# A change to a kernel

A Trainium2 kernel in raw Bass. Each change is traced through the code before it is run; then its result is given, and at the end why.

## The inputs

From the reference program:

~~~python
kernel_name = 'mk_flamingo_gated_d1_seqx_r8_9073a9'
~~~

The reference program's inputs, by name, type and shape:

~~~text
x: float32 [32, 64, 512]
ctx_4096: float32 [32, 64, 512]
g_xattn: float32 [1]
g_ffn: float32 [1]
L0_xattn_Wq: float32 [4096, 512]
L0_xattn_Wk: float32 [1024, 512]
L0_xattn_Wv: float32 [1024, 512]
L0_xattn_Wd: float32 [512, 4096]
L0_ffn_gate_w: float32 [1792, 512]
L0_ffn_gate_su: float32 [1792, 4]
L0_ffn_gate_sv: float32 [4, 512]
L0_ffn_up_w: float32 [1792, 512]
L0_ffn_up_su: float32 [1792, 4]
L0_ffn_up_sv: float32 [4, 512]
L0_ffn_down_w: float32 [512, 1792]
L0_ffn_down_su: float32 [512, 4]
L0_ffn_down_sv: float32 [4, 1792]
~~~

## The kernel

This version passes the check below. Parts that the changes do not touch are left out, as marked.

~~~python
from contextlib import ExitStack
import concourse.bass as bass
from concourse import mybir
F32 = mybir.dt.float32
F32R = mybir.dt.float32r
ALU = mybir.AluOpType
ACT = mybir.ActivationFunctionType
AX = mybir.AxisListType
P = 128
B, S, D = 32, 64, 512
T = B * S
TT = T // P
KC = D // P
HKV, G, DK = 8, 4, 128
C = 256
NCH = T // C
CB = C // S
CT = C // P
NU = HKV * NCH
I = 1792
NJ = I // P
NP = 3 * NJ
R = 4
# ... lines 24 to 26 left out
NB = 2
BT = T // (2 * NB)
NHP = HKV * G // 2
NV, NK = NCH, HKV // 2
Q0 = NV + NK
NQ = Q0 + NB * NHP
NW = NQ - NV
NF = NB * NJ
# ... lines 35 to 37 left out
def flamingo(nc, es, x, ctx_t, g_xattn, g_ffn, w1, wq, wd, wf, sf_l, sf_r, out):
    base = 16512
    def at(kib, name, shape, dt=F32):
        return nc.alloc_sbuf_tensor_at(name, shape, dt, offset=base + int(kib * 1024))
    def sem(name):
        return es.enter_context(nc.semaphore(name))
    def f32(ap):
        return ap.bitcast(F32)
    kd = nc.dram_tensor("k_scratch", [HKV, NCH, P, C], F32).ap()
    vd = nc.dram_tensor("v_scratch", [HKV, NCH, P, CT, DK], F32).ap()
    qd = nc.dram_tensor("q_scratch", [HKV, NCH, P, 2, CB, 2, S], F32).ap()
    ed = nc.dram_tensor("ffn_eff_scratch", [NP, P, D], F32).ap()
    ident = at(0, "ident", [P, P])
    mask2 = at(0.5, "mask2", [P, 2, S])
    mask = at(1, "mask", [P, S])
    tg = at(1.25, "tg", [P, 2])
# ... lines 54 to 61 left out
    row_max = at(1.53125, "row_max", [P, CB * G // 2])
    row_sum = at(1.5625, "row_sum", [P, CB * G // 2])
    row_inv = at(1.59375, "row_inv", [P, CB * G // 2])
# ... lines 65 to 87 left out
    v_st = [at(177, "v_st0", [P, HKV, CT, DK]), at(185, "v_st1", [P, HKV, CT, DK])]
    kq = [at(177, "kq0", [P, 2, 4, C]), at(185, "kq1", [P, 2, 4, C])]
    q_st = [at(177, "q_st0", [P, 4, CB, 2, S]), at(185, "q_st1", [P, 4, CB, 2, S])]
# ... lines 91 to 100 left out
    q_sb = [at(3, "q_sb0", [P, 2, CB, 2, S]), at(7, "q_sb1", [P, 2, CB, 2, S])]
    X = at(23, "X", [P, TT, D])
    wd_raw = at(55, "wd_raw", [P, G, D])
    wd_hi = [at(63, "wd_hi0", [P, G, D], F32R), at(147, "wd_hi1", [P, G, D], F32R)]
    wd_lo = [at(71, "wd_lo0", [P, G, D], F32R), at(155, "wd_lo1", [P, G, D], F32R)]
    k_sb = [at(11, "k_sb0", [P, C]), at(12, "k_sb1", [P, C])]
    v_sb = [at(13, "v_sb0", [P, CT, DK]), at(14, "v_sb1", [P, CT, DK])]
    prob = [at(15, "prob0", [P, CB * G // 2, S]), at(203, "prob1", [P, CB * G // 2, S])]
    pt = [at(17, "pt0", [P, CT, G * S]), at(205, "pt1", [P, CT, G * S])]
    o_hi = [at(163, "o_hi0", [P, G, C], F32R), at(171, "o_hi1", [P, G, C], F32R)]
    o_lo = [at(167, "o_lo0", [P, G, C], F32R), at(19, "o_lo1", [P, G, C], F32R),
            at(135, "o_lo2", [P, G, C], F32R)]
# ... lines 113 to 126 left out
    f1 = at(11, "f1", [P, BT])
    f5 = at(13, "f5", [P, BT])
    ft1 = at(15, "ft1", [P, BT])
    ft2 = at(17, "ft2", [P, BT])
    bank = [es.enter_context(nc.psum_tensor(f"bank{i}", [P, 512], F32)) for i in range(8)]
# ... lines 132 to 150 left out
    g_t2, g_fs, g_fw, g_dn, g_c22 = sem("g_t2"), sem("g_fs"), sem("g_fw"), sem("g_dn"), sem("g_c22")
# ... lines 152 to 157 left out
    p_yf, p_xt2 = sem("p_yf"), sem("p_xt2")
    a_c0, a_chi, a_k, a_w1, a_tanh = sem("a_c0"), sem("a_chi"), sem("a_k"), sem("a_w1"), sem("a_tanh")
    a_xt, a_xhi, a_wa, a_s1, a_s5, a_c11 = (sem("a_xt"), sem("a_xhi"), sem("a_wa"), sem("a_s1"), sem("a_s5"),
                                            sem("a_c11"))
    a_lr, a_wd, a_exp, a_pt, a_o, a_xt2 = (sem("a_lr"), sem("a_wd"), sem("a_exp"), sem("a_pt"), sem("a_o"),
                                           sem("a_xt2"))
    a_st = sem("a_st")
    a_x2hi, a_fw, a_dn, a_f1, a_f5, a_silu, a_d = (sem("a_x2hi"), sem("a_fw"), sem("a_dn"), sem("a_f1"),
                                                   sem("a_f5"), sem("a_silu"), sem("a_d"))
    v_const, v_wk = sem("v_const"), sem("v_wk")
    v_bn, v_ln, v_eps, v_xn, v_xlo = sem("v_bn"), sem("v_ln"), sem("v_eps"), sem("v_xn"), sem("v_xlo")
    v_t1, v_t2, v_c22, v_c21, v_c12 = sem("v_t1"), sem("v_t2"), sem("v_c22"), sem("v_c21"), sem("v_c12")
    v_lr, v_e = sem("v_lr"), sem("v_e")
# ... lines 171 to 176 stand in the diff
    E_GAP = (NV - 1, NV)
    E_AT = {q: m for m, q in enumerate(q for q in range(NQ) if q not in E_GAP)}
    E_MOVE = E_AT[NV + 1]
    STATS = {q: m for m, q in enumerate((0, 3, 5, 7, 11, 15, 19, 23))}
    APPLY, COLUMNS, X_SPLIT = ({q + n: m for q, m in STATS.items()} for n in range(1, 4))
    WD_FIRST = range(NQ - 8, NQ - 4)
    WV_ORDER = (0, 4, 3, 2, 1, 5, 6)
    def c_load(j):
        return j + 3 if j else 0
    def c_buffer(i):
# ... lines 187 to 203 left out
    def split(q, ap):
        if q < Q0:
            return ap.rearrange("p (n c) -> p n c", n=4)
        return ap.rearrange("p (n c s) -> p n c s", n=4, c=2)
    NWD = NU // 4
    def second(u):
        return u % (NU // 2) // 4, 4 * (u // (NU // 2)) + u % 4
    def o_buffer(u):
        return 2 if u == 1 else u % 2
    def last_unit(m):
        return NU // 2 * (m // 4) + NU // 2 - 4 + m % 4
    NPAIR = NU // 2
    def output_bank(u, t):
        return t if u < NU - 2 else 4 + 2 * (u - NU + 2) + t
    def score_bank(u):
        return 6 if u < 2 else 6 + u % 2
    def prob_bank(u):
        return 7 if u == 0 else 2 + u % 2
    def value_bank(u):
        return 6 if u == NU - 1 else 2 if u % 2 else 4
    WD_STEP = {2 * k + 1 + n: (k + 1, (2 * n, 2 * n + 1)) for k in range(NWD - 1) for n in range(2)}
    ROWS1 = {18 + 3 * m: m for m in range(4)}
    COLUMNS1, SPLIT1 = ({p + n: m for p, m in ROWS1.items()} for n in range(1, 3))
    ROWS2 = {0: 4, 3: 5, 6: 6, 9: 7}
    COLUMNS2 = {2: 4, 5: 5, 8: 6, 12: 7}
# ... lines 229 to 234 stand in the diff
    @block.sync
    def _(sp):
        def load_c(i):
            if 3 <= i < 6:
                sp.wait_ge(a_chi, i - 1)
                sp.wait_ge(c_split, i - 2)
            if i >= 6:
                sp.wait_ge(g_cl, 3 * (i - 4))
            sp.dma_start(c_buffer(i)[:, :, :], ctx_t[LOADS[i]]).then_inc(d_c[i % 2], 16)
        def store_k(c):
# ... lines 245 to 256 left out
        def load_w(w):
# ... lines 258 to 260 left out
            elif w < 4:
# ... lines 262 to 304 left out
        def load_wd(k):
            if k:
                sp.wait_ge(g_wd, 4 * k)
            sp.dma_start(wd_raw[:, :, :], wd[k % HKV].rearrange("p (e d) -> p e d", e=G)).then_inc(d_wd, 16)
        def load_q_k(u):
            g, c = second(u)
            last = (c // 4) * NHP + 2 * g + 1
            if u >= 2:
                sp.wait_ge(p_st, u - 1)
            for n in (last - 1, last):
# ... lines 315 to 318 left out
        def load_v(u):
# ... lines 320 to 322 left out
            sp.dma_start(v_sb[u % 2][:, :, :], vd[g, c]).then_inc(d_v[u % 2], 16)
# ... lines 324 to 364 left out
        for q in range(NQ):
            quad_dmas(q)
            if q == NQ - 3:
                load_wd(1)
            if q == NQ - 1:
# ... lines 370 to 377 left out
            if q in range(Q0 + NHP + 1, Q0 + NHP + 5):
                n = q - Q0 - NHP - 1
                sp.dma_start(X[:, 4 * n:4 * n + 4, :], x[4 * n:4 * n + 4].rearrange("n p d -> p n d")).then_inc(d_X, 16)
# ... lines 381 to 400 left out
        for i in range(NU):
            if 4 <= i + 2 < NU:
                load_q_k(i + 2)
            if 3 <= i + 1 < NU:
# ... lines 405 to 407 left out
            if i == NU - 8:
                sp.wait_ge(d_eo, 16 * NP)
                for n in range(2):
                    sp.wait_ge(d_qo[n], 16 * NB * NHP // 2)
                load_f(0)
                load_down(0)
        for n in range(1, NF):
            load_f(n)
            if n >= 2:
                load_down(n - 1)
            if n == NJ + 2:
                sp.wait_ge(v_yf, 8 * NJ)
# ... lines 420 to 426 stand in the diff
    @block.tensor
    def _(pe):
        def three_pass(to, pairs, start=True, stop=True, onto=False):
            n = 0
            for (ah, al), (bh, bl) in pairs:
                for a, b in ((ah, bh), (ah, bl), (al, bh)):
                    last = pe.matmul(to, a, b, start=(start and n == 0), stop=(stop and n == 3 * len(pairs) - 1),
                                     skip_group_check=onto)
                    n += 1
            return last
        def keys(c):
# ... lines 438 to 441 left out
            for h in range(HKV):
# ... lines 443 to 449 left out
                if c == 0 and h == 0:
# ... lines 451 to 453 left out
                    last = three_pass(to, pairs[2:], start=False)
                else:
                    last = three_pass(to, pairs)
                if h % 2:
                    last.then_inc(p_k, 1)
        def columns(m):
            for p in range(2):
# ... lines 461 to 463 left out
                for k in range(KC):
                    last = pe.transpose(bank[4 + p][:, k * P:(k + 1) * P], x_st[:, p, k * P:(k + 1) * P], ident[:, :])
                last.then_inc(p_xt, 1)
# ... lines 467 to 477 left out
        def product(q, n, to, a, b, onto=False):
# ... lines 479 to 489 left out
        def quad(q):
# ... lines 491 to 505 left out
            if q >= NQ - 2:
                score_transposes(q - NQ + 2)
            if q == NQ - 1:
                weighted_values(0)
            if q:
                pe.wait_ge(v_t2, q)
# ... lines 512 to 524 left out
            pe.wait_ge(v_t1, q + 1)
            product(q, 7, 1, 5, 5, onto=True)
            if q in E_AT:
                effective(E_AT[q])
            pe.wait_ge(a_s5, q + 1)
            product(q, 3, 2, 6, 2, onto=True)
        def scores(u):
            pe.wait_ge(d_q[u % 2], 16 * (u // 2 + 1))
            pe.wait_ge(d_k[u % 2], 16 * (u // 2 + 1))
            if u == 3:
                pe.wait_ge(v_e, NP)
                pe.wait_ge(a_pt, 1)
            elif u:
                pe.wait_ge(v_add, u if u < 3 else u - 1)
            for t in range(CT):
                for b in range(2):
                    cb = 2 * t + b
                    last = pe.matmul(bank[score_bank(u)][b * S:(b + 1) * S, t * 256:(t + 1) * 256],
                                     k_sb[u % 2][:, cb * S:(cb + 1) * S],
                                     q_sb[u % 2][:, :, cb, :, :].rearrange("p a e s -> p a (e s)"),
                                     start=True, stop=True)
            last.then_inc(p_st, 1)
        def score_transposes(u):
            pe.wait_ge(a_st, u + 1)
            for n in range(4):
                last = pe.transpose(bank[score_bank(u)][:, n * P:(n + 1) * P],
                                    prob[u % 2][:, 2 * n:2 * n + 2, :].rearrange("p b k -> p (b k)"), ident[:, :])
            last.then_inc(p_s, 1)
        def prob_transposes(u):
# ... lines 554 to 556 left out
            elif u == 1:
                pe.wait_ge(v_c21, NQ)
            else:
                pe.wait_ge(v_o, 2 * (u - u % 2))
                if u // 2 in COLUMNS1:
                    pe.wait_ge(a_xt2, 2 * COLUMNS1[u // 2] + 2)
            for t in range(CT):
                for ep in range(2):
                    last = pe.transpose(bank[prob_bank(u)][:, (2 * t + ep) * P:(2 * t + ep + 1) * P],
                                        prob[u % 2][:, 4 * t + 2 * ep:4 * t + 2 * ep + 2, :].rearrange("p b k -> p (b k)"),
                                        ident[:, :])
            last.then_inc(p_pt, 1)
        def weighted_values(u):
            pe.wait_ge(a_pt, u + 1)
            pe.wait_ge(d_v[u % 2], 16 * (u // 2 + 1))
            if u == 0:
                pe.wait_ge(a_xt, 16)
            elif u == 1:
                pe.wait_ge(v_c12, NQ)
                pe.wait_ge(v_c21, NQ)
            elif u == NU - 1:
# ... lines 578 to 596 stand in the diff
                pe.wait_ge(a_c11, NQ)
                pe.wait_ge(v_t2, NQ)
            three_pass(bank[output_bank(u, t)][:, :],
                       [((o_hi[ob][:, e, t * P:(t + 1) * P], o_lo[o_buffer(u)][:, e, t * P:(t + 1) * P]),
                         (wd_hi[par][:, e, :], wd_lo[par][:, e, :])) for e in range(G)]).then_inc(p_y, 1)
        def columns2(m, banks):
            for p in range(2):
                pe.wait_ge(g_xn, 2 * m + p + 1)
                for k in range(KC):
                    last = pe.transpose(bank[banks[p]][:, k * P:(k + 1) * P], xn2[:, p, k * P:(k + 1) * P], ident[:, :])
                last.then_inc(p_xt2, 1)
        for q in range(NQ):
            if q == NQ - 2:
                scores(0)
            if q == NQ - 1:
                prob_transposes(0)
                scores(1)
            quad(q)
        prob_transposes(1)
        for p in range(1, NPAIR):
            u = 2 * p
            scores(u)
            scores(u + 1)
            if p > 1:
                weighted_values(u - 2)
            weighted_values(u - 1)
            score_transposes(u)
            score_transposes(u + 1)
            output(u - 2, 0)
            output(u - 2, 1)
            if p in COLUMNS1:
                pe.wait_ge(v_o, 2 * u)
                columns2(COLUMNS1[p], (2, 3))
            output(u - 1, 0)
            output(u - 1, 1)
            prob_transposes(u)
            prob_transposes(u + 1)
        def ffn_product(n, number, to, a, b, onto=False):
            blk = n // NJ
            lo = x2_lo_last[:, :, 0] if blk == 1 and b == 6 else x2_lo[blk][:, :, b]
            three_pass(bank[to][:, :].rearrange("p (s t) -> p s t", s=4),
                       [((wf_hi[:, a, k, :], wf_lo[:, a, k, :]), (x2_hi[blk][:, :, b, k, :], lo[:, :, k, :]))
                        for k in range(2)], start=not onto, onto=onto).then_inc(p_f[number], 1)
        def gate_up(n):
            if n % NJ == 0:
                pe.wait_ge(a_x2hi, 4 * (n // NJ + 1))
                pe.wait_ge(v_x2lo, 4 if n == 0 else 12)
            pe.wait_ge(a_fw, 3 * n + 1)
            pe.wait_ge(g_fw, 3 * n + 1)
            if n:
                pe.wait_ge(v_d, 2 * n - 1)
            else:
                pe.wait_ge(v_y, 2 * (NU - 2) - 1)
# ... lines 650 to 652 left out
            if n:
                pe.wait_ge(v_f2, n)
            else:
                pe.wait_ge(v_y, 2 * (NU - 2))
# ... lines 657 to 659 left out
            else:
                weighted_values(NU - 2)
                weighted_values(NU - 1)
            ffn_product(n, 5, 2, 3, 3)
            if n:
                pe.wait_ge(v_f21, n)
            if n in COLUMNS2:
                pe.wait_ge(v_yf, 8 * (n - 1))
# ... lines 668 to 672 left out
            ffn_product(n, 7, 1, 5, 5, onto=True)
            pe.wait_ge(a_f5, n + 1)
            ffn_product(n, 3, 2, 6, 2, onto=True)
        def down(n):
            pe.wait_ge(a_dn, n + 1)
            pe.wait_ge(g_dn, n + 1)
            b = d_buffer(n)
            if n + 1 in COLUMNS2:
                pe.wait_ge(a_xt2, 2 * COLUMNS2[n + 1] + 2)
            for k in range(8):
# ... lines 683 to 693 stand in the diff
        gate_up(0)
        for u in (NU - 2, NU - 1):
            for t in range(2):
                output(u, t)
        gate_up(1)
        down(0)
        for n in range(2, NF):
            gate_up(n)
            down(n - 1)
        down(NF - 1)
    @block.scalar
    def _(a):
        def chi(c):
# ... lines 707 to 709 left out
            a.activation(c_hi[c % 2][:, :, :], c_buffer(c)[:, :, :], ACT.Copy).then_inc(a_chi, 1)
        def wv_hi_of(n):
# ... lines 712 to 719 left out
            a.activation(wv_hi[:, k, :, :], raw, ACT.Copy).then_inc(a_wvh, 1)
        def keys_out(c):
            for n in range(4):
# ... lines 723 to 725 left out
                a.activation(k_st[:, 2 * n:2 * n + 2, :], bank[n % 2][:, :].rearrange("p (h t) -> p h t", h=2),
                             ACT.Copy).then_inc(a_k, 1)
                if 1 <= c <= 2 and 4 * (c - 1) + n < 7:
                    wv_hi_of(4 * (c - 1) + n)
        def c_combinations(j):
# ... lines 731 to 744 left out
            a.activation(cc[:, s, 0, 0:2, :, :].rearrange("p n k t -> p (n k) t"), raw[:, :, :P],
                         ACT.Copy).then_inc(a_ch, 1)
            a.activation(cc[:, s, 0, 2, :, :], raw[:, 2:, P:], ACT.Copy).then_inc(a_ch, 1)
            a.activation(cc[:, s, 0, 3:7, :, :], ct[:, :, :, :], ACT.Copy).then_inc(a_ch, 1)
        def apply1(m):
            a.wait_ge(g_nm, m + 1)
            for p in range(2):
                a.activation(x_st[:, p, :], x_st[:, p, :], ACT.Identity, bias=shift[:, p:p + 1],
                             scale=rstd[:, p:p + 1]).then_inc(a_xn, 1)
        def x_columns(m):
# ... lines 755 to 757 left out
            a.activation(xb[:, 1:3, :, :], bank[4][:, :].rearrange("p (n k t) -> p n k t", n=2, k=2),
                         ACT.Copy).then_inc(a_xt, 1)
            a.wait_ge(p_xt, 2 * m + 2)
            a.activation(xb[:, 0:4:3, :, :], bank[5][:, :].rearrange("p (n k t) -> p n k t", n=2, k=2),
                         ACT.Copy).then_inc(a_xt, 1)
        def x_hi(m):
# ... lines 764 to 770 left out
            a.activation(xc[m // 4][:, m % 4, 0, :, :, :], xb[:, 1:8, :, :], ACT.Copy).then_inc(a_xhi, 1)
        def left_hi(w):
# ... lines 773 to 776 left out
            elif w == 1:
# ... lines 778 to 780 left out
            a.activation(wa_hi[p][:, 0:2, :, :].rearrange("p n k d -> p (n k d)"), raw[:, 0, :],
                         ACT.Copy).then_inc(a_wa, 1)
            a.activation(wa_hi[p][:, 2, :, :].rearrange("p k d -> p (k d)"), raw[:, 1, D // 2:],
                         ACT.Copy).then_inc(a_wa, 1)
            a.wait_ge(g_s, 4 * (w + 1))
            a.activation(wa_hi[p][:, 3:7, :, :], sums[:, :, :, :], ACT.Copy).then_inc(a_wa, 1)
        def lr_hi(m):
# ... lines 788 to 790 left out
            a.activation(el[:, :], el_raw[m >= E_MOVE][:, :], ACT.Copy).then_inc(a_lr, 1)
            a.activation(er[:, :], er_raw[m >= E_MOVE][:, :], ACT.Copy).then_inc(a_lr, 1)
        def quad(q):
            w = q - NV
            if q == NQ - 1:
                probs_out(0)
            if q >= NQ - 2:
                scores_out(q - NQ + 2)
            if -1 <= w < NW - 1 and q < NQ - 1:
                left_hi(w + 1)
            a.wait_ge(p_p[1], q + 1)
            if q:
                a.wait_ge(v_t2, q)
            a.activation(s1[:, :], bank[0][:, :], ACT.Copy).then_inc(a_s1, 1)
# ... lines 805 to 811 left out
            a.activation(s5[:, :], bank[2][:, :], ACT.Copy).then_inc(a_s5, 1)
            if q + 2 < NCH:
                c_combinations(q + 2)
            if q == NQ - 1:
                out_hi(0)
            if q >= NQ - 2:
                exponentials(q - NQ + 2)
# ... lines 819 to 829 left out
            a.activation(result(q, 0, 0), split(q, bank[0][:, :]), ACT.Copy).then_inc(a_c11, 1)
            if q in APPLY:
                apply1(APPLY[q])
        def output_hi(k, e):
            if e == 0:
                a.wait_ge(d_wd, 16 * (k + 1))
                if k >= 2:
                    a.wait_ge(p_y, 8 * (k - 1))
                if k == 1:
                    a.wait_ge(p_p[3], NQ)
                    a.wait_ge(v_e, NP)
            a.activation(wd_hi[k % 2][:, e, :], wd_raw[:, e, :], ACT.Copy).then_inc(a_wd, 1)
        def scores_out(u):
# ... lines 843 to 845 left out
            elif u == 1:
# ... lines 847 to 849 left out
            a.activation(prob[u % 2][:, :, :].rearrange("p n k -> p (n k)"), bank[score_bank(u)][:, :],
                         ACT.Copy).then_inc(a_st, 1)
        def exponentials(u):
            a.wait_ge(v_sub, u + 1)
            a.activation(prob[u % 2][:, :, :], prob[u % 2][:, :, :], ACT.Exp, scale=SCALE).then_inc(a_exp, 1)
        def probs_out(u):
            a.wait_ge(p_pt, u + 1)
            if u >= 2:
                a.wait_ge(p_o, u - 1)
            a.activation(pt[u % 2][:, :, :].rearrange("p t k -> p (t k)"), bank[prob_bank(u)][:, :],
                         ACT.Copy).then_inc(a_pt, 1)
        def out_hi(u):
# ... lines 862 to 870 stand in the diff
            if m:
                a.wait_ge(v_x2lo, m if m <= 4 else 2 * m - 4)
            a.activation(xb2[:, 1:3, :, :], bank[banks[0]][:, :].rearrange("p (n k t) -> p n k t", n=2, k=2),
                         ACT.Copy).then_inc(a_xt2, 1)
            a.wait_ge(p_xt2, 2 * m + 2)
            a.activation(xb2[:, 0:4:3, :, :], bank[banks[1]][:, :].rearrange("p (n k t) -> p n k t", n=2, k=2),
                         ACT.Copy).then_inc(a_xt2, 1)
        def x2_hi_of(m):
            blk, s = m // 4, m % 4
            if m < 4:
# ... lines 881 to 883 left out
            if m == 4:
                a.wait_ge(p_y, 2 * NU)
            if m == 7:
                a.wait_ge(p_yf, 8 * 12)
            a.activation(x2_hi[blk][:, s].rearrange("p n k t -> p (n k) t"),
                         xb2[:, 1:8, :, :].rearrange("p n k t -> p (n k) t"), ACT.Copy).then_inc(a_x2hi, 1)
        def gate_up_hi(n, part):
            if part == 0:
# ... lines 892 to 894 left out
                a.activation(wf_hi[:, 0:2, :, :].rearrange("p n k d -> p (n k d)"), f_raw[:, 0, :],
                             ACT.Copy).then_inc(a_fw, 1)
            if part == 1:
                if n:
                    a.wait_ge(p_f[4], n)
                a.activation(wf_hi[:, 2, :, :].rearrange("p k d -> p (k d)"), f_raw[:, 1, D // 2:],
                             ACT.Copy).then_inc(a_fw, 1)
            if part == 2:
# ... lines 903 to 905 left out
                a.activation(wf_hi[:, 3:7, :, :], fs[:, :, :, :], ACT.Copy).then_inc(a_fw, 1)
        def down_hi(n):
            a.wait_ge(d_dn, 16 * (n + 1))
            if 0 < n < NF - 1:
                a.wait_ge(p_yf, 8 * n)
            a.activation(dn_hi[n == NF - 1][:, :], dn_raw[:, :], ACT.Copy).then_inc(a_dn, 1)
        def d_hi_of(n, half):
            a.wait_ge(v_m, 2 * n + half + 1)
            if n >= 2:
                a.wait_ge(p_yf, 8 * (n - 1))
# ... lines 916 to 921 stand in the diff
                a.wait_ge(v_m, 2 * n - 1)
            a.activation(f1[:, :], bank[0][:, :], ACT.Copy).then_inc(a_f1, 1)
            if n == 0:
                out_hi(NU - 2)
                out_hi(NU - 1)
            if n in COLUMNS2:
                x2_columns(COLUMNS2[n], (4, 5))
            a.wait_ge(p_f[5], n + 1)
            if n:
                a.wait_ge(v_m, 2 * n)
            a.activation(f5[:, :], bank[2][:, :], ACT.Copy).then_inc(a_f5, 1)
            if n == NF - 1:
                down_hi(n)
            a.wait_ge(p_f[2], n + 1)
            a.activation(bank[0][:, :], bank[0][:, :], ACT.Silu).then_inc(a_silu, 1)
            if n + 1 < NF:
                gate_up_hi(n + 1, 0)
                gate_up_hi(n + 1, 1)
            d_hi_of(n, 0)
            if n + 1 < NF:
# ... lines 942 to 948 stand in the diff
                down_hi(n)
        a.wait_ge(d_c0, 16)
        a.activation(c_hi[0][:, :2, :], c_first[:, :2, :], ACT.Copy).then_inc(a_c0, 1)
        for n in range(HKV):
            if n == 1:
                a.wait_ge(d_c1, 16)
                a.activation(c_hi[0][:, 2:, :], c_first[:, 2:, :], ACT.Copy).then_inc(a_chi, 1)
            a.wait_ge(d_w1[n // 2 + 1 if n else 0], 16)
            a.activation(wk_hi[:, n, :, :].rearrange("p k d -> p (k d)"), wk_raw[:, n, :], ACT.Copy).then_inc(a_w1, 1)
        chi(1)
# ... lines 959 to 962 left out
        a.activation(tg[:, :], graw[:, :], ACT.Tanh).then_inc(a_tanh, 1)
# ... lines 964 to 968 left out
        for q in range(NQ):
            quad(q)
            if q in WD_FIRST:
                if q == WD_FIRST[0]:
                    a.wait_ge(p_p[3], Q0 + NHP)
                output_hi(0, q - WD_FIRST[0])
        for p in range(1, NPAIR):
            u = 2 * p
            if p > 1:
                probs_out(u - 2)
            probs_out(u - 1)
            scores_out(u)
            scores_out(u + 1)
# ... lines 982 to 997 stand in the diff
        probs_out(NU - 2)
        probs_out(NU - 1)
        for n in range(NF):
            ffn(n)
    @block.vector
    def _(v):
        def c0_lo(half):
            part = slice(2 * half, 2 * half + 2)
            v.wait_ge(a_chi if half else a_c0, 1)
            v.tensor_tensor(c_lo[0][:, part, :], c_first[:, part, :], f32(c_hi[0][:, part, :]),
                            ALU.subtract).then_inc(v_c1 if half else v_c0, 1)
        def wv_sums():
# ... lines 1010 to 1014 left out
            v.tensor_tensor(wvs[:, 0], a21, a22, ALU.add).then_inc(v_ws, 1)
# ... lines 1016 to 1026 left out
        def ln_bn(rows):
            for p in range(2):
                v.bn_stats(bn[:, p, :], rows(p)).then_inc(v_bn, 1)
        def ln_moments(n):
# ... lines 1031 to 1036 left out
            v.tensor_scalar(veps[:, :], moments[:, :, 1], EPS, None, ALU.add).then_inc(v_eps, 1)
            if n < 8:
                v.tensor_scalar(neg_mean[:, :], moments[:, :, 0], -1.0, None, ALU.mult).then_inc(v_nm, 1)
# ... lines 1040 to 1046 left out
        def lr_lo(m):
            v.wait_ge(a_lr, 2 * (m + 1))
            n = m >= E_MOVE
            for to, raw, part in ((el, el_raw[n], slice(64, 96)), (er, er_raw[n], slice(32, 64))):
                v.tensor_tensor(to[part, :], raw[part, :], f32(to[part, :]), ALU.subtract).then_inc(v_lr, 1)
        def effective(m):
# ... lines 1053 to 1056 left out
            v.tensor_tensor(e_eff[:, :], bank[7][:, :], e_raw[m >= E_MOVE][:, :], ALU.mult).then_inc(v_e, 1)
        def quad(q):
# ... lines 1059 to 1063 left out
            v.tensor_tensor(t1[:, :], bank[1][:, :], s1[:, :], ALU.add).then_inc(v_t1, 1)
# ... lines 1065 to 1068 left out
            if q == NQ - 1:
                out_lo(0)
            if q >= NQ - 2:
                normalised(q - NQ + 2)
# ... lines 1073 to 1075 left out
            v.tensor_tensor(t2[:, :], bank[1][:, :], s1[:, :], ALU.add).then_inc(v_t2, 1)
            if q >= NQ - 2:
                effective(E_AT[q])
            v.wait_ge(v_t2, q + 1)
# ... lines 1080 to 1088 left out
            v.tensor_tensor(result(q, 1, 1), split(q, t2[:, :]), split(q, s5[:, :]), ALU.add).then_inc(v_c22, 1)
# ... lines 1090 to 1093 left out
            v.tensor_tensor(result(q, 0, 1), split(q, bank[2][:, :]), split(q, t1[:, :]), ALU.add).then_inc(v_c12, 1)
            if q in E_AT and q < NQ - 2:
# ... lines 1096 to 1100 left out
        rows = [P, CB * G // 2, S]
        def masked_minus_max(u):
            v.wait_ge(p_s, u + 1)
            v.tensor_tensor(prob[u % 2][:, :, :], bank[score_bank(u)][:, :].rearrange("p (n k) -> p n k", k=S),
                            mask[:, :].rearrange("p (o k) -> p o k", o=1).broadcast_to(rows), ALU.add
                            ).then_inc(v_add, 1)
            v.wait_ge(v_add, u + 1)
            v.tensor_reduce(row_max[:, :], prob[u % 2][:, :, :], AX.X, ALU.max).then_inc(v_max, 1)
            v.wait_ge(v_max, u + 1)
            v.tensor_tensor(prob[u % 2][:, :, :], prob[u % 2][:, :, :],
                            row_max[:, :].rearrange("p (n o) -> p n o", o=1).broadcast_to(rows),
                            ALU.subtract).then_inc(v_sub, 1)
        def normalised(u):
            v.wait_ge(a_exp, u + 1)
            v.tensor_reduce(row_sum[:, :], prob[u % 2][:, :, :], AX.X, ALU.add).then_inc(v_sum, 1)
            v.wait_ge(v_sum, u + 1)
            v.reciprocal(row_inv[:, :], row_sum[:, :]).then_inc(v_inv, 1)
            v.wait_ge(v_inv, u + 1)
            v.tensor_tensor(prob[u % 2][:, :, :], prob[u % 2][:, :, :],
                            row_inv[:, :].rearrange("p (n o) -> p n o", o=1).broadcast_to(rows),
                            ALU.mult).then_inc(v_p, 1)
        def out_lo(u):
            if u >= 2:
# ... lines 1124 to 1134 stand in the diff
            if u == 0 and t == 0:
                v.wait_ge(d_X, 64)
            to = X[:, CT * second(u)[1] + t, :]
            v.scalar_tensor_tensor(to, bank[output_bank(u, t)][:, :], tg[:, 0:1], to, ALU.mult, ALU.add).then_inc(v_y, 1)
        def stats2(m):
            v.wait_ge(v_y, 2 * last_unit(m) + 2)
            if m:
                v.wait_ge(g_xn, 2 * m)
            ln_bn(lambda p: X[:, 2 * m + p, :])
        def x2_sums(m):
            n = 4 * (m - 4)
# ... lines 1146 to 1152 left out
        def x2_lo_of(m, last=False):
            blk, s = m // 4, m % 4
            v.wait_ge(a_x2hi, m + 1)
            for to, part in ([(x2_lo[0], slice(0, 7))] if blk == 0 else
                             [(x2_lo_last, slice(6, 7))] if last else [(x2_lo[1], slice(0, 6))]):
# ... lines 1158 to 1161 left out
        def ffn_sums(n):
            v.wait_ge(p_f[6], n + 1)
            v.wait_ge(a_f1, n + 1)
            if n:
                v.wait_ge(v_f12, n)
            v.tensor_tensor(ft1[:, :], bank[1][:, :], f1[:, :], ALU.add).then_inc(v_f1, 1)
        def gated(n):
            v.wait_ge(p_f[7], n + 1)
            if n:
                v.wait_ge(g_c22, n)
            v.tensor_tensor(ft2[:, :], bank[1][:, :], f1[:, :], ALU.add).then_inc(v_f2, 1)
            v.wait_ge(v_f2, n + 1)
            v.tensor_tensor(f1[:, :], ft2[:, :], bank[3][:, :], ALU.subtract).then_inc(v_f21, 1)
            v.wait_ge(v_f21, n + 1)
            v.wait_ge(a_silu, 2 * n + 1)
            v.tensor_tensor(bank[0][:, :], bank[0][:, :], f1[:, :], ALU.mult).then_inc(v_m, 1)
            if n:
                add_ffn(n - 1, (0,))
            v.wait_ge(p_f[3], n + 1)
            v.tensor_tensor(bank[2][:, :], bank[2][:, :], ft1[:, :], ALU.add).then_inc(v_f12, 1)
        def d_lo_of(n, half):
            v.wait_ge(a_d, 2 * n + half + 1)
            if n >= 2:
                v.wait_ge(p_yf, 8 * (n - 1))
            v.tensor_tensor(d_lo[d_buffer(n)][:, half, :], bank[2 * half][:, :], f32(d_hi[d_buffer(n)][:, half, :]),
                            ALU.subtract).then_inc(v_d, 1)
        def gated_second(n):
            v.wait_ge(a_silu, 2 * n + 2)
            v.wait_ge(g_c22, n + 1)
            v.tensor_tensor(bank[2][:, :], bank[2][:, :], f5[:, :], ALU.mult).then_inc(v_m, 1)
# ... lines 1192 to 1199 stand in the diff
        c0_lo(0)
        for n in range(HKV):
            if n == 1:
                c0_lo(1)
            v.wait_ge(a_w1, n + 1)
            v.tensor_tensor(wk_lo[:, n, :, :].rearrange("p k d -> p (k d)"), wk_raw[:, n, :],
                            f32(wk_hi[:, n, :, :]).rearrange("p k d -> p (k d)"), ALU.subtract).then_inc(v_wk, 1)
        wv_sums()
        for n in range(7):
            wv_lo_of(n)
        for q in range(NQ):
            if q >= NQ - 2:
                masked_minus_max(q - NQ + 2)
            quad(q)
        v.wait_ge(a_tanh, 1)
        for p in range(1, NPAIR):
            u = 2 * p
            if p > 1:
                add_to_x(u - 3, 1)
                out_lo(u - 2)
            masked_minus_max(u)
            out_lo(u - 1)
            add_to_x(u - 2, 0)
            masked_minus_max(u + 1)
            add_to_x(u - 2, 1)
            normalised(u)
            normalised(u + 1)
            add_to_x(u - 1, 0)
            if p in SPLIT1:
                x2_lo_of(SPLIT1[p])
            if p in ROWS1:
                stats2(ROWS1[p])
                ln_moments(8 + ROWS1[p])
        add_to_x(NU - 3, 1)
        for n in range(NF):
            ffn_sums(n)
            if n == 0:
                out_lo(NU - 2)
                out_lo(NU - 1)
            if n - 1 in COLUMNS2:
                x2_lo_of(COLUMNS2[n - 1], last=True)
            if n - 1 in ROWS2:
                ln_moments(8 + ROWS2[n - 1])
            if n in COLUMNS2:
                x2_sums(COLUMNS2[n])
            gated(n)
            if n:
                add_ffn(n - 1, (1, 2, 3))
                d_lo_of(n, 0)
# ... lines 1249 to 1255 stand in the diff
                d_lo_of(0, 1)
                for u in (NU - 2, NU - 1):
                    for k in range(2):
                        add_to_x(u, k)
            if n in COLUMNS2:
                x2_lo_of(COLUMNS2[n])
            if n in ROWS2:
                stats2(ROWS2[n])
        add_ffn(NF - 1, range(8))
    @block.gpsimd
    def _(g):
# ... lines 1267 to 1272 left out
        g.affine_select(out=mask2[:, :, :], in_=mask2[:, :, :], compare_op=ALU.is_ge, fill=MASKED, base=0,
                        pattern=[[-S, 2], [-1, S]], channel_multiplier=1).then_inc(g_const, 2)
# ... lines 1275 to 1305 left out
        def ln_pow(n):
# ... lines 1307 to 1310 left out
            if n < 8:
                g.wait_ge(g_pow, n + 1)
                g.wait_ge(v_nm, n + 1)
                g.tensor_tensor(shift[:, :], neg_mean[:, :], rstd[:, :], ALU.mult).then_inc(g_nm, 1)
# ... lines 1315 to 1322 left out
        def left_sums(w):
# ... lines 1324 to 1334 left out
            g.tensor_tensor(to[0], a21, a22, ALU.add).then_inc(g_s, 1)
# ... lines 1336 to 1340 left out
        def left_lo(w):
            p, raw, sums = w % 2, w_raw[w_buffer(w)], ws[w_buffer(w)]
            raws = (raw[:, 0, :], raw[:, 1, D // 2:], sums[:, :, :, :].rearrange("p n k d -> p (n k d)"))
            for n, (part, raw) in enumerate(zip((slice(0, 2), slice(2, 3), slice(3, 7)), raws)):
# ... lines 1345 to 1352 left out
        def apply2(m):
# ... lines 1354 to 1356 left out
            for p in range(2):
                g.tensor_scalar(xn2[:, p, :], X[:, 2 * m + p, :], moments[:, p, 0:1], rstd[:, p:p + 1], ALU.subtract,
                                ALU.mult).then_inc(g_xn, 1)
# ... lines 1360 to 1367 left out
        def ffn_left_sums(n):
# ... lines 1369 to 1375 left out
            g.tensor_tensor(to[0], a21, a22, ALU.add).then_inc(g_fs, 1)
# ... lines 1377 to 1381 left out
        def ffn_left_lo(n, part):
            g.wait_ge(a_fw, 3 * n + part + 1)
            cols, raw = ((slice(0, 2), f_raw[:, 0, :]), (slice(2, 3), f_raw[:, 1, D // 2:]),
                         (slice(3, 7), fs[:, :, :, :].rearrange("p n k d -> p (n k d)")))[part]
# ... lines 1386 to 1388 left out
        def down_lo(n):
            g.wait_ge(a_dn, n + 1)
            g.tensor_tensor(dn_lo[n == NF - 1][:, :], dn_raw[:, :], f32(dn_hi[n == NF - 1][:, :]),
                            ALU.subtract).then_inc(g_dn, 1)
        def second_up(n):
            g.wait_ge(v_f2, n + 1)
            g.wait_ge(a_f5, n + 1)
            g.tensor_tensor(f5[:, :], ft2[:, :], f5[:, :], ALU.add).then_inc(g_c22, 1)
        def ffn(n):
            if n + 1 < NF:
                ffn_left_sums(n + 1)
                ffn_left_lo(n + 1, 0)
            if n == NF - 1:
                down_lo(n)
            if n:
                second_up(n)
            if n + 1 < NF:
                ffn_left_lo(n + 1, 1)
                ffn_left_lo(n + 1, 2)
            if n == 0:
                second_up(n)
            if n - 1 in ROWS2:
                ln_pow(8 + ROWS2[n - 1])
# ... lines 1412 to 1417 stand in the diff
        c_combinations_lo(0)
        c_lo_of(3)
        c_sums(1)
        c_combinations_lo(1)
        for q in range(NQ):
            w = q - NV
            if q + 2 < NCH:
                c_sums(q + 2)
                c_combinations_lo(q + 2)
            if 0 <= w + 1 < NW:
# ... lines 1428 to 1436 left out
        for p in range(1, NPAIR):
            if p in WD_STEP:
                k, heads = WD_STEP[p]
                for e in heads:
                    output_lo(k, e)
            if p in COLUMNS1:
                x2_sums(COLUMNS1[p])
            if p in ROWS1:
                ln_pow(8 + ROWS1[p])
                apply2(ROWS1[p])
            if p == F_FIRST:
                ffn_left_sums(0)
                for part in range(3):
# ... lines 1450 to 1455 stand in the diff
    from concourse.bass_utils import run_bass_kernel_spmd
    a = {k: np.asarray(v) for k, v in inputs.items()}
    K4 = lambda w: w.reshape(KC, P, -1)
    wk = K4(a["L0_xattn_Wk"].T).reshape(KC, P, HKV, DK).transpose(2, 1, 0, 3).reshape(HKV, P, D)
    wv = K4(a["L0_xattn_Wv"].T).reshape(KC, P, 2, 512).transpose(2, 0, 1, 3).reshape(2 * KC, P, 512)
    wq = K4(a["L0_xattn_Wq"].T).reshape(KC, P, HKV, G, DK).transpose(2, 1, 3, 0, 4).reshape(HKV, P, G * D)
    wd = a["L0_xattn_Wd"].T.reshape(HKV, G, DK, D).transpose(0, 2, 1, 3).reshape(HKV, P, G * D)
    ctx = a["ctx_4096"].reshape(NCH, C, KC, P).transpose(0, 3, 2, 1)
    up = [K4(a[f"L0_ffn_{n}_w"].T).reshape(KC, P, NJ, P).transpose(2, 1, 0, 3).reshape(NJ, P, D) for n in ("gate", "up")]
    down = a["L0_ffn_down_w"].T.reshape(NJ, P, D)
# ... lines 1466 to 1468 left out
    for n, name in enumerate(("gate", "up", "down")):
        for s in range(KC):
            rows = slice(R * s, R * s + R)
# ... lines 1472 to 1474 left out
            left[:, n, :, rows] = l[:, None]
            right[:, n, :, rows, s] = r[:, None]
# ... lines 1477 to 1487 left out
    return r.results[0]["out"].reshape(B, S, D)
~~~

## The check

Each version is built for the chip and then run in the instruction-level simulator with its race detector on. The run must end, and the outputs must be finite and agree with the reference within bounds. A version can fail by a data race, a semaphore race, a deadlock, NaN or inf, wrong values, a read of memory that it has not written, or a refusal by the build. The simulator fills memory that was never written with NaN and refuses most reads of bytes that still belong to an earlier tile.

## Change 1, to the kernel above

~~~diff
--- before.py
+++ after.py
@@ -171,6 +171,7 @@
     v_add, v_max, v_sub, v_sum, v_inv, v_p = (sem("v_add"), sem("v_max"), sem("v_sub"), sem("v_sum"),
                                               sem("v_inv"), sem("v_p"))
     v_o, v_y, v_x2s, v_x2lo = sem("v_o"), sem("v_y"), sem("v_x2s"), sem("v_x2lo")
+    a_yf, g_yf = sem("a_yf"), sem("g_yf")
     v_f1, v_f2, v_f21, v_f12, v_m, v_d, v_yf = (sem("v_f1"), sem("v_f2"), sem("v_f21"), sem("v_f12"), sem("v_m"),
                                                 sem("v_d"), sem("v_yf"))
     LOADS = [0, 1, 2, 3, *range(1, NCH)]
@@ -229,6 +230,8 @@
     F_FIRST = NPAIR - 2
     def d_buffer(n):
         return 0 if n % 2 == 0 else 1 if n < 13 else 2
+    def down_bank(n, k):
+        return 4 + k % 4 if n < NF - 1 else (0, 1, 3, 4, 2, 5, 6, 7)[k]
     def ffn_tile(n, k):
         return 2 * (4 * (n // NJ) + k % 4) + k // 4
     block = es.enter_context(nc.Block())
@@ -420,7 +423,7 @@
                 sp.dma_start(out[:TT // 2].rearrange("n p d -> p n d"), X[:, :TT // 2, :]).then_inc(d_out, 16)
         load_down(NF - 1)
         for k in range(8):
-            sp.wait_ge(v_yf, 8 * (NF - 1) + k + 1)
+            sp.wait_ge(v_yf, 8 * (NF - 1) - 3 + k + 1)
             t = ffn_tile(NF - 1, k)
             sp.dma_start(out[t], X[:, t, :]).then_inc(d_out, 16)
         sp.wait_ge(d_out, 16 * 9)
@@ -578,19 +581,18 @@
                 pe.wait_ge(v_add, NU)
             else:
                 pe.wait_ge(v_o, 2 * u - 2)
-            for t in range(CT):
-                for b in range(2):
-                    rows = slice(b * S, (b + 1) * S)
-                    last = pe.matmul(bank[value_bank(u) + b][:, t * 256:(t + 1) * 256], v_sb[u % 2][rows, t, :],
-                                     pt[u % 2][rows, t, :], start=True, stop=True)
+            for t, b in ((0, 0), (1, 1), (0, 1), (1, 0)):
+                rows = slice(b * S, (b + 1) * S)
+                last = pe.matmul(bank[value_bank(u) + t][:, b * 256:(b + 1) * 256], v_sb[u % 2][rows, t, :],
+                                 pt[u % 2][rows, t, :], start=True, stop=True)
             last.then_inc(p_o, 1)
         def output(u, t):
             par, ob = (u // 4) % 2, u % 2
             if t == 0:
-                pe.wait_ge(a_o, 2 * u + 2)
-                pe.wait_ge(v_o, 2 * u + 2)
                 pe.wait_ge(g_wd, 4 * (u // 4) + 4)
                 pe.wait_ge(a_wd, 4 * (u // 4) + 4)
+            pe.wait_ge(a_o, 2 * u + t + 1)
+            pe.wait_ge(v_o, 2 * u + t + 1)
             if 0 < u < NU - 2:
                 pe.wait_ge(v_y, 2 * u + t - 1)
             elif u == 0:
@@ -683,11 +685,20 @@
                 half, cols = k // 4, slice(k % 4 * P, (k % 4 + 1) * P)
                 if k % 4 == 0:
                     pe.wait_ge(v_d, 2 * n + half + 1)
-                if 8 * n + k >= 4:
+                if n == NF - 1:
+                    if k == 1:
+                        pe.wait_ge(v_f2, NF)
+                    elif k == 2:
+                        pe.wait_ge(v_f21, NF)
+                    elif k == 3:
+                        pe.wait_ge(v_yf, 8 * n - 3)
+                    elif k >= 5:
+                        pe.wait_ge(a_yf, k - 4)
+                elif 8 * n + k >= 4:
                     pe.wait_ge(v_yf, 8 * n + k - 3)
                 else:
                     pe.wait_ge(v_y, 2 * (NU - 2) + k + 1)
-                to = bank[4 + k % 4][:, :]
+                to = bank[down_bank(n, k)][:, :]
                 pe.matmul(to, d_hi[b][:, half, cols], dn_hi[n == NF - 1][:, :], start=True, stop=False)
                 pe.matmul(to, d_hi[b][:, half, cols], dn_lo[n == NF - 1][:, :], start=False, stop=False)
                 pe.matmul(to, d_lo[b][:, half, cols], dn_hi[n == NF - 1][:, :], start=False, stop=True).then_inc(p_yf, 1)
@@ -862,9 +873,9 @@
             a.wait_ge(p_o, u + 1)
             if u >= 2:
                 a.wait_ge(p_y, 2 * u - 2)
-            for b in range(2):
-                a.activation(o_hi[u % 2][:, :, :].rearrange("p e (t b s) -> p b t e s", t=CT, b=2)[:, b],
-                             bank[value_bank(u) + b][:, :].rearrange("p (t e s) -> p t e s", t=CT, e=G),
+            for t in range(CT):
+                a.activation(o_hi[u % 2][:, :, :].rearrange("p e (t b s) -> p t b e s", t=CT, b=2)[:, t],
+                             bank[value_bank(u) + t][:, :].rearrange("p (b e s) -> p b e s", b=2, e=G),
                              ACT.Copy).then_inc(a_o, 1)
         def x2_columns(m, banks):
             a.wait_ge(p_xt2, 2 * m + 1)
@@ -916,6 +927,18 @@
             if n == 13:
                 a.wait_ge(v_x2lo, 12)
             a.activation(d_hi[d_buffer(n)][:, half, :], bank[2 * half][:, :], ACT.Copy).then_inc(a_d, 1)
+        def scaled(k):
+            n = NF - 2
+            a.wait_ge(p_yf, 8 * n + k + 1)
+            if k == 5:
+                a.wait_ge(v_m, 2 * NF - 1)
+            elif k == 6:
+                a.wait_ge(v_f12, NF)
+            else:
+                a.wait_ge(g_c22, NF)
+                a.wait_ge(v_f21, NF)
+            a.activation((f1, ft1, ft2)[k - 5][:, :], bank[down_bank(n, k)][:, :], ACT.Copy,
+                         scale=tg[:, 1:2]).then_inc(a_yf, 1)
         def ffn(n):
             a.wait_ge(p_f[1], n + 1)
             if n:
@@ -942,7 +965,12 @@
                 gate_up_hi(n + 1, 2)
             a.wait_ge(v_f12, n + 1)
             a.activation(bank[2][:, :], bank[2][:, :], ACT.Silu).then_inc(a_silu, 1)
+            if n == NF - 1:
+                scaled(5)
+                scaled(6)
             d_hi_of(n, 1)
+            if n == NF - 1:
+                scaled(7)
             if n in COLUMNS2:
                 x2_hi_of(COLUMNS2[n])
             if n < NF - 1:
@@ -982,16 +1010,16 @@
             if p > 1:
                 out_hi(u - 2)
             out_hi(u - 1)
+            if p in WD_STEP:
+                k, heads = WD_STEP[p]
+                for e in heads:
+                    output_hi(k, e)
             exponentials(u)
             exponentials(u + 1)
             if p in COLUMNS1:
                 x2_columns(COLUMNS1[p], (2, 3))
             if p in SPLIT1:
                 x2_hi_of(SPLIT1[p])
-            if p in WD_STEP:
-                k, heads = WD_STEP[p]
-                for e in heads:
-                    output_hi(k, e)
             if p == F_FIRST:
                 for part in range(3):
                     gate_up_hi(0, part)
@@ -1124,11 +1152,11 @@
                 v.wait_ge(p_y, 2 * u - 2)
             if u == 3:
                 v.wait_ge(d_eo, 16 * NP)
-            for b in range(2):
-                v.wait_ge(a_o, 2 * u + b + 1)
-                lo, hi = (o[:, :, :].rearrange("p e (t b s) -> p b t e s", t=CT, b=2)[:, b]
+            for t in range(CT):
+                v.wait_ge(a_o, 2 * u + t + 1)
+                lo, hi = (o[:, :, :].rearrange("p e (t b s) -> p t b e s", t=CT, b=2)[:, t]
                           for o in (o_lo[o_buffer(u)], o_hi[u % 2]))
-                v.tensor_tensor(lo, bank[value_bank(u) + b][:, :].rearrange("p (t e s) -> p t e s", t=CT, e=G), f32(hi),
+                v.tensor_tensor(lo, bank[value_bank(u) + t][:, :].rearrange("p (b e s) -> p b e s", b=2, e=G), f32(hi),
                                 ALU.subtract).then_inc(v_o, 1)
         def add_to_x(u, t):
             v.wait_ge(p_y, 2 * u + t + 1)
@@ -1192,8 +1220,10 @@
         def add_ffn(n, tiles):
             for k in tiles:
                 v.wait_ge(p_yf, 8 * n + k + 1)
+                if n == NF - 1 and k >= 5:
+                    v.wait_ge(g_yf, k - 4)
                 to = X[:, ffn_tile(n, k), :]
-                v.scalar_tensor_tensor(to, bank[4 + k % 4][:, :], tg[:, 1:2], to, ALU.mult, ALU.add).then_inc(v_yf, 1)
+                v.scalar_tensor_tensor(to, bank[down_bank(n, k)][:, :], tg[:, 1:2], to, ALU.mult, ALU.add).then_inc(v_yf, 1)
         v.wait_ge(g_const, 6)
         for n in range(2):
             v.tensor_copy(mask[n * S:(n + 1) * S, :], mask2[n * S:(n + 1) * S, n, :]).then_inc(v_const, 1)
@@ -1249,7 +1279,8 @@
                 gated_second(n)
                 add_ffn(n - 1, (4,))
                 d_lo_of(n, 1)
-                add_ffn(n - 1, (5, 6, 7))
+                if n < NF - 1:
+                    add_ffn(n - 1, (5, 6, 7))
             else:
                 d_lo_of(0, 0)
                 gated_second(0)
@@ -1412,6 +1443,10 @@
                 apply2(ROWS2[n - 1])
             if n < NF - 1:
                 down_lo(n)
+        def add_scaled(k):
+            to = X[:, ffn_tile(NF - 2, k), :]
+            g.wait_ge(a_yf, k - 4)
+            g.tensor_tensor(to, to, (f1, ft1, ft2)[k - 5][:, :], ALU.add).then_inc(g_yf, 1)
         c_sums(0)
         c_lo_of(1)
         c_lo_of(2)
@@ -1450,6 +1485,8 @@
                     ffn_left_lo(0, part)
         for n in range(NF):
             ffn(n)
+        for k in range(5, 8):
+            add_scaled(k)
 def kernel(**inputs):
     import numpy as np
     import concourse.bacc as bacc
~~~

### Trace

1. Hunks in order.
- Semaphores `a_yf`, `g_yf` are added.
- `down_bank(n, k)` is added: `4 + k % 4`, or (0,1,3,4,2,5,6,7) for n = NF-1.
- SP: the last eight stores wait on `v_yf` three lower.
- PE `weighted_values`: banks are indexed by t, columns by b, in the order (0,0),(1,1),(0,1),(1,0). `output`: waits are per t.
- PE `down`: new waits for the last n, with `down_bank`.
- ACT `out_hi`: per-t views. `scaled(k)` is added, writing f1/ft1/ft2 from banks 5, 6, 7. It is called in `ffn(NF-1)`.
- ACT: the WD_STEP block moves before `exponentials`.
- DVE `out_lo`: per-t views. `add_ffn`: a `g_yf` wait and `down_bank`. Tiles 5, 6, 7 of n = NF-2 are dropped.
- GpSimd: `add_scaled(k)` is added after the loop.

2. Constants: T=2048, NCH=8, NU=64, NV=8, NK=4, NHP=16, Q0=12, NQ=44, NP=42, NF=28, BT=512. E_AT has 44-2=42 entries, equal to NP.

3. Is the new PV layout consistent? The matmul writes `bank[value_bank(u) + t][:, b * 256:(b + 1) * 256]`, 256 = e·s columns. The readers use `"p (b e s) -> p b e s"` on the same bank, and destination `"p e (t b s) -> p t b e s"[:, t]` is [P, b, e, s]. `output(u, t)` reads `o_hi[ob][:, e, t * P:(t + 1) * P]`, exactly the t half. Three free dims per operand, fp32, and 512 columns per bank are legal. Values agree with the old ones.

4. Are the per-t waits sufficient? ACT increments a_o after half t, so 2u+t+1 covers halves up to t; v_o likewise. For u=0: 1 then 2; u=31: 63 then 64; u=63: 127 then 128. The banks written: u<62 uses banks 0 and 1, for 0<u<62 still under v_y. u=62 writes bank 4+t and its value bank is also 4+t. Can output(62,0) overwrite half 1? Half 0 lives in bank 4, read by ACT (a_o 125) and DVE (v_o 125); half 1 is in bank 5 and waits for 126. u=63 uses 6+t for both. This closes; the old by-b layout would not have allowed it.

5. Does the PV order put two row tiles into one bank at once? K is 64 rows, so b selects the row tile. The old code tied bank to b; now bank A gets row tile 0 in matmul 1 and row tile 64 in matmul 3. The Trainium skill's PSUM page says two TensorE writes from different row tiles into one bank × quadrant collide when simultaneous. The TensorE page says matmuls start and end in program order. Matmul 2 (row 64, bank B) runs beside matmul 1; matmul 3 uses the same row tile as matmul 2, so it streams after matmul 2 has streamed, and matmul 2 started after matmul 1 with equal length 256. So 1 and 3 do not stream together. Matmul 4 (row 0, bank B) follows 3, hence follows 2's stream. The pairs running together, 1/2 and 3/4, are on different banks. No semaphore stands between 1 and 3, so this rests on queue behaviour; a detector that demands a wait would object. A remaining risk. `start=True` clears bits only, and nothing here accumulates, so values hold.

6. Other users of the value banks: prob_transposes(2p) waits v_o 4p, all halves through unit 2p-1; weighted_values(u) waits v_o 2u-2, all of unit u-2. Whole-unit counts are unchanged by the swap.

7. Can the moved `output_hi` block ACT? At p=3 (u=6) it waits `p_y` 8 for k=2: outputs 0..3, the last of them issued by PE at p=2. These need a_o 8 (ACT at p=2) and v_o 8 and v_y 6 (DVE before `normalised` at p=2). In general p=2k-1 waits for outputs through 4k-5 = u-3, from step p-1. At p=23 PE step 22 holds columns2(1), whose g_xn comes from step 21. At p=1 it waits p_p[3] 44, v_e 42 and d_wd 32; none needs exponentials(2). Waits for heads 2 and 3: none. The SP placement of later load_wd calls is left out. No printed cycle appears; g_wd 4k comes from output_lo(k-1) at step 2k-2.

8. v_yf totals. Adds through n=25 give 208; n=26 adds only 0..4, giving 213 = 8·27-3. The last eight give 214..221. SP waits 216-3+k+1 = 214..221, matching. down(26) k=7 waits 212, reachable. No other wait above 213 is printed except those adjusted.

9. down(27) by bank.
- k=0 bank 0: v_d 55 means d_lo half 0 read it, after a_d 55.
- k=1 bank 1: v_f2 28, the last read of bank 1, after ffn_sums.
- k=2 bank 3: v_f21 28, the subtraction that reads it.
- k=3 bank 4: v_yf 213, add 4 of n=26 done.
- k=4 bank 2: v_d 56.
- k=5,6,7 banks 5,6,7: a_yf 1,2,3, after the ACT reads. DVE's earlier reads of those banks were waited for by down(26).
DVE reads through the same `down_bank`.

10. Are f1, ft1, ft2 free for `scaled`? f1: v_m 55 is gated(27)'s multiply, its last reader. ft1: v_f12 28, the addition reading it. ft2: v_f21 28 and g_c22 28 cover DVE and second_up. Each is [P, 512], as is X's tile. The scale `tg[:, 1:2]` was written by ACT itself; is that same-engine read ordered? DVE waits `a_tanh` 1 before the pairs and ACT later waits v_m 55, so completion is covered.

11. Is there a cycle at the tail? scaled(5) waits p_yf 214, down(26) k=5, which needs v_yf 210 (DVE add 1, after gated(27)), and of ACT's counts gated(27) itself waits only for the earlier Silu on bank 0. scaled(6) needs v_yf 211 and scaled(7) 212, all before DVE's d_lo_of(27,0). DVE then waits a_d 55, already issued. d_lo_of(27,1) needs a_d 56, after scaled(6), which does not need it. gated_second has its a_silu 56 before scaled(5). The chain runs.

12. X tiles. ffn_tile(26,k) equals ffn_tile(27,k). GpSimd's update of k=5 follows DVE's add for n=25, count 206: p_yf 214 implies PE saw v_yf 210, then a_yf 1. For 6 and 7: 211 ≥ 207, 212 ≥ 208. DVE's last add waits g_yf 1..3, and the SP store waits that add. GpSimd touches SBUF only. ACT has already multiplied by the gate, so a plain add is the right sum.

13. Forecast: no printed line gives a certain fault. The riskiest new access is the shared PSUM bank across row tiles in weighted_values, closed by the interleaved order (0,0),(1,1),(0,1),(1,0) with in-order matmuls; a bank conflict report is the main alternative. A pass is expected.

Verdict before the run: it passes the check (chance of passing: 77 in 100).

### Result

The version failed with a data race.

~~~text
PsumBankConflict: PSUM bank conflict (core 0): PE WRITE(bank4) and the earlier PE WRITE(bank4) both use PSUM bank 4, partitions 0-31, and nothing orders them: the earlier instruction is PE instruction #2322 and engine PE is only synchronized with PE instructions through #2311. PSUM collision: two Tensor Engine matmuls from different row tiles (stationary operands at SBUF partitions 0 and 64, tiling mode 64x128) write the same PSUM bank quadrant (partitions 0-127 and 0-127) without ordering. The PE array runs different row tiles of one tiling mode concurrently; on trn2 this is NRT error 1004 (PSUM_COLLISION) at 4 or more fp32 columns per matmul and silently wrong sums at 1-2 columns.
Prior Instruction I-4431 :  PE Matmult wait:S[a_xt]>=16 out=[dt.float32@bank4_set:[[512, 128], [1, 256]]] in=[dt.float32@pt0_130_set:[[512, 64], [1, 256]], dt.float32@v_sb0_126_set:[[256, 64], [1, 128]]] start_tensor_calc=True stop_tensor_calc=True tile_size=(64, 128) tile_position=(0, 0) 
Current Instruction I-4433 :  PE Matmult out=[dt.float32@bank4_set+256:[[512, 128], [1, 256]]] in=[dt.float32@pt0_130_set+32768:[[512, 64], [1, 256]], dt.float32@v_sb0_126_set+16384:[[256, 64], [1, 128]]] start_tensor_calc=True stop_tensor_calc=True tile_size=(64, 128) tile_position=(64, 0) 
~~~

## Trying a fix

Step 5 named this hazard: I-4431 (row tile 0) and I-4433 (row tile 64) are matmuls 1 and 3 of `weighted_values(0)`, both writing `bank4`; PE is synchronized only through #2311, before #2322. Matmuls 2 and 4 share `bank5` likewise. Each pair needs a completion wait, keeping banks by `t`.

~~~diff
--- before.py
+++ after.py
@@ -172,5 +172,5 @@
                                               sem("v_inv"), sem("v_p"))
     v_o, v_y, v_x2s, v_x2lo = sem("v_o"), sem("v_y"), sem("v_x2s"), sem("v_x2lo")
-    a_yf, g_yf = sem("a_yf"), sem("g_yf")
+    a_yf, g_yf, p_half = sem("a_yf"), sem("g_yf"), sem("p_half")
     v_f1, v_f2, v_f21, v_f12, v_m, v_d, v_yf = (sem("v_f1"), sem("v_f2"), sem("v_f21"), sem("v_f12"), sem("v_m"),
                                                 sem("v_d"), sem("v_yf"))
@@ -582,8 +582,12 @@
             else:
                 pe.wait_ge(v_o, 2 * u - 2)
-            for t, b in ((0, 0), (1, 1), (0, 1), (1, 0)):
+            for n, (t, b) in enumerate(((0, 0), (1, 1), (0, 1), (1, 0))):
+                if n == 2:
+                    pe.wait_ge(p_half, 2 * u + 2)
                 rows = slice(b * S, (b + 1) * S)
                 last = pe.matmul(bank[value_bank(u) + t][:, b * 256:(b + 1) * 256], v_sb[u % 2][rows, t, :],
                                  pt[u % 2][rows, t, :], start=True, stop=True)
+                if n < 2:
+                    last.then_inc(p_half, 1)
             last.then_inc(p_o, 1)
         def output(u, t):
~~~

Units 0 to 63 each call `weighted_values` once, in order, so `p_half` is exactly 2u+2 when matmuls 1 and 2 have finished. The wait orders 1 before 3 and 2 before 4, and depends only on matmuls already issued, so it adds no cycle. The remaining risks are one more semaphore and a second fault in the new tail or in the moved `output_hi` block, whose `load_wd` partners are not all printed. A pass is likely. Chance of passing: 86 in 100.

The patched version passed the check.

The run confirms that a completion wait removes the conflict and that no second fault shows; the patched version was not run on a chip. The patch cures the fault and keeps banks by `t`. It gives up the overlap of the first two matmuls with the last two. It also orders slightly more than needed: the third needs only the first, so 2u+1 there and 2u+2 before the fourth would do.

## Why change 1 failed

The Trainium skill's PSUM page gives the rule: matmuls of different row tiles may not write one bank quadrant at the same time, and software has to order them; disjoint columns do not help. Before the change, `bank[value_bank(u) + b]` took the bank from the same b as `rows`, so within a unit each bank received one row tile and needed no wait.

On a chip the harm is unclear. The skill gives error 1004 for simultaneous writes and asks software to synchronise row tiles. It also says matmuls start and end in program order, which with matmul 2 on the third's row tile may keep the writes a few nanoseconds apart. Not run.

The trace in hindsight. Step 5 found the exact pair and cited the right page, then let the interleaving stand as protection: "this rests on queue behaviour; a detector that demands a wait would object". Step 13 turned that into "closed by the interleaved order". What was assumed is that program order counts as ordering between row tiles. The cited page leaves that synchronisation to software; no wait is printed among the four matmuls, and the check includes a race detector. That was enough to forecast a failure by a reported bank conflict.

The timing argument in step 5 also set aside the thin margin: the TensorE page gives about 4 ns between starts of different row tiles, so the end of the first matmul's stream and the start of the third's would be separated by little more than that.

Step 3 compared the layouts for values and operand shape only. The old layout, bank by b, was the very thing that kept row tiles apart.

The counts in steps 4 and 7 to 12 hold on recount. The patched version keeps those lines as the change wrote them, and it passed.

To carry over. When a change re-indexes the PSUM bank of matmuls with K below 128, list row tile and bank for each. Two row tiles of one tiling mode in one bank quadrant need a wait or an explicit drain between them; issue order alone is not enough.
